# A change to a kernel

A Trainium2 kernel in raw Bass. Each change is traced through the code before it is run; then its result is given, and at the end why.

## The inputs

From the reference program:

~~~python
kernel_name = 'mk_decoder_preln_d4_seqx_r8_e74a7a'
~~~

The reference program's inputs, by name, type and shape:

~~~text
x: float32 [4, 512, 128]
ctx_1024: float32 [4, 32, 128]
mask_BxSxS2_bk0: bool [4, 512, 32]
mask_SxS2_ik1: int32 [512, 32]
L0_attn_ln1_g: float32 [128]
L0_attn_ln1_b: float32 [128]
L0_attn_wq: float32 [128, 128]
L0_attn_wk: float32 [128, 128]
L0_attn_wv: float32 [128, 128]
L0_attn_wo: float32 [128, 128]
L0_attn_ln2_g: float32 [128]
L0_attn_ln2_b: float32 [128]
L0_attn_w1: float32 [128, 512]
L0_attn_w2: float32 [512, 128]
L0_xattn_Wq: float32 [128, 128]
L0_xattn_Wkv: float32 [128, 256]
L0_xattn_Wproj: float32 [128, 128]
L0_xattn_bproj: float32 [128]
L0_ffn_gate_w: float32 [128, 8]
L0_ffn_gate_b: float32 [8]
L0_ffn_w1: float32 [8, 128, 1024]
L0_ffn_b1: float32 [8, 1024]
L0_ffn_w2: float32 [8, 512, 128]
L0_ffn_b2: float32 [8, 128]
L1_attn_rms_weight: float32 [128]
L1_attn_w_A: float32 [128, 128]
L1_attn_b_A: float32 [128]
L1_attn_w_x: float32 [128, 128]
L1_attn_w_sidegate: float32 [128, 128]
L1_attn_w_output: float32 [128, 128]
L1_attn_w_o: float32 [128, 128]
L1_xattn_Wq: float32 [128, 128]
L1_xattn_Wk: float32 [128, 128]
L1_xattn_Wv: float32 [128, 128]
L1_ffn_norm1_w: float32 [128]
L1_ffn_w1: float32 [512, 128]
L1_ffn_act_scale: float32 [1]
L1_ffn_act_bias: float32 [1]
L1_ffn_norm2_w: float32 [512]
L1_ffn_w2: float32 [128, 512]
L2_attn_qkv_w: float32 [3072, 128]
L2_attn_z_w: float32 [1024, 128]
L2_attn_b_w: float32 [8, 128]
L2_attn_a_w: float32 [8, 128]
L2_attn_conv_w: float32 [3072, 1, 4]
L2_attn_dt_bias: float32 [8]
L2_attn_A_log: float32 [8]
L2_attn_norm_w: float32 [128]
L2_attn_out_w: float32 [128, 1024]
L2_xattn_Wq: float32 [128, 128]
L2_xattn_bq: float32 [128]
L2_xattn_Wk: float32 [128, 128]
L2_xattn_bk: float32 [128]
L2_xattn_Wv: float32 [128, 128]
L2_xattn_bv: float32 [128]
L2_xattn_Wo: float32 [128, 128]
L2_xattn_bo: float32 [128]
L2_ffn_gate_w: float32 [64, 128]
L2_ffn_w_gate: float32 [64, 96, 128]
L2_ffn_w_up: float32 [64, 96, 128]
L2_ffn_w_down: float32 [64, 128, 96]
L3_attn_Wq: float32 [128, 128]
L3_attn_bq: float32 [128]
L3_attn_Wk: float32 [128, 128]
L3_attn_bk: float32 [128]
L3_attn_Wv: float32 [128, 128]
L3_attn_bv: float32 [128]
L3_attn_Wo: float32 [128, 128]
L3_attn_bo: float32 [128]
L3_attn_gamma: float32 [128]
L3_attn_beta: float32 [128]
L3_xattn_Wq: float32 [128, 128]
L3_xattn_bq: float32 [128]
L3_xattn_Wk: float32 [128, 128]
L3_xattn_bk: float32 [128]
L3_xattn_Wv: float32 [128, 128]
L3_xattn_bv: float32 [128]
L3_xattn_Wo: float32 [128, 128]
L3_xattn_bo: float32 [128]
L3_ffn_Wm: float32 [1536, 128]
L3_ffn_Wp: float32 [128, 1536]
L3_ffn_Wc1: float32 [32, 128]
L3_ffn_Wc2: float32 [1536, 32]
~~~

## The kernel

This version passes the check below. Parts that the changes do not touch are left out, as marked.

~~~python
import itertools
from contextlib import ExitStack, contextmanager
import numpy as np
import concourse.bass as bass
from concourse import mybir
ALU = mybir.AluOpType
ACT = mybir.ActivationFunctionType
AX = mybir.AxisListType
F32 = mybir.dt.float32
F32R = mybir.dt.float32r
BF16 = mybir.dt.bfloat16
I32 = mybir.dt.int32
B, S, D, M = 4, 512, 128, 32
T = B * S
P = 128
NT, TB = T // P, S // P
H, HD = 16, 8
LN_EXP = "natural_log_exp_and_others"
MAGIC = 12582912.0
BIG0_AT = 14336
EXPERT_GROUPS = ((0, 1), (2, 3))
SORTED = (max(len(g) for g in EXPERT_GROUPS) * 2 * S + 8 * (P - 1)) // P
counted = []
class Kit:
    pass
# ... lines 26 to 37 left out
def after(eng, sem, n):
    if n > 0:
        eng.wait_ge(sem, n)
# ... lines 41 to 47 left out
def sl(i, n=S):
    return slice(i * n, (i + 1) * n)
def norm(nc, k, src, dst, eps, inner=None, scaled=None, onto=None):
    with ExitStack() as mem, stage(nc, "centred squared var ln inv used ratio ln2 inv2 chain") as (block, s):
        sb = lambda n, w: mem.enter_context(nc.sbuf_tensor(f"{n}_{nc.next_id()}", [P, w], F32))
        sq, rs = sb("sq", 2 * S), sb("rs", 2 * S)
        tt = sb("tt", 2 * S) if inner else None
        xc, var = k.ps[0:4], k.ps[4:8]
# ... lines 56 to 59 left out
                    nc.tensor.matmul(xc[b][:, :], k.w["centre"], src[:, sl(b)], start=True, stop=True).then_inc(s["centred"], 1)
                if b:
                    pe.wait_ge(s["squared"], b)
                    nc.tensor.matmul(var[b - 1][:, :], k.mean, sq[:, sl((b - 1) % 2)], start=True, stop=True).then_inc(s["var"], 1)
# ... lines 64 to 113 left out
def l0_attention(nc, k, x, y, a, res):
    names = ("centred squared var ln inv gained y_ready a_ready k_tok v_tok q_feat kv den proj k_min k_exp k_phi v_copy q_min q_exp q_phi "
             "kv_mask log rec_ready o_ready done zeroed")
    with ExitStack() as mem, stage(nc, names) as (block, s):
        sb = lambda n, w: mem.enter_context(nc.sbuf_tensor(f"{n}_{nc.next_id()}", [P, w], F32))
        km, ke, vt, qm, qe, sq, rs, ts = ([sb(n, S) for _ in range(2)] for n in ("km", "ke", "vt", "qm", "qe", "sq", "rs", "ts"))
        o, rec, kvm, zm = sb("o", S), sb("rec", S), sb("kvm", P), sb("zm", P)
        xc, var, pk, pv, pq, pn, pd = k.ps[0:2], k.ps[2], k.ps[3], k.ps[4], k.ps[5], k.ps[6], k.ps[7]
# ... lines 122 to 130 left out
        def _(pe):
            def centre(b):
                after(pe, s["y_ready"], b - 1)
                nc.tensor.matmul(xc[b % 2], k.w["centre"], x[:, sl(b)], start=True, stop=True).then_inc(s["centred"], 1)
            def variance(b):
                pe.wait_ge(s["squared"], b + 1)
                after(pe, s["ln"], 2 * b)
                nc.tensor.matmul(var, k.mean, sq[b % 2][:, :], start=True, stop=True).then_inc(s["var"], 1)
            def project_in(b):
# ... lines 140 to 164 left out
            def project_out(b):
                pe.wait_ge(s["o_ready"], b + 1)
                pe.wait_ge(s["log"], b + 1)
                nc.tensor.matmul(po, k.w["L0_attn_wo"], o[:, :], start=True, stop=True).then_inc(s["proj"], 1)
# ... lines 169 to 186 left out
        def _(act):
# ... lines 188 to 191 left out
            def invert(b):
                r, t = rs[b % 2][:, :], ts[b % 2][:, :]
                act.wait_ge(s["var"], b + 1)
                after(act, s["y_ready"], b - 1)
                nc.scalar.activation(t, var, ACT.Ln, scale=1.0 + 1e-5, bias=k.eps[1e-10]).then_inc(s["ln"], 1)
                nc.scalar.activation(r, var, ACT.Ln, bias=k.eps[1e-5]).then_inc(s["ln"], 1)
                act.wait_ge(s["ln"], 2 * b + 2)
                nc.scalar.activation(t, t, ACT.Exp, scale=-0.5).then_inc(s["inv"], 1)
                nc.scalar.activation(r, r, ACT.Exp, scale=-0.5).then_inc(s["inv"], 1)
# ... lines 201 to 244 left out
                    nc.vector.tensor_tensor(res[:, sl(c)], y[:, sl(c)], po, ALU.add).then_inc(s["done"], 1)
# ... lines 246 to 263 left out
def l0_lookup_mlp(nc, k, res, y, x):
    C = 4
    N = B * C
    names = "centred squared var ln inv h_ready added up rounded limited grid act down done chain"
    with ExitStack() as mem, stage(nc, names) as (block, s):
        sb = lambda n, w: mem.enter_context(nc.sbuf_tensor(f"{n}_{nc.next_id()}", [P, w], F32))
        r, g = [sb("r", S) for _ in range(4)], [sb("g", S) for _ in range(4)]
        sq, rs = ([sb(n, S) for _ in range(2)] for n in ("sq", "rs"))
        w1, w2 = k.w["L0_attn_w1"], k.w["L0_attn_w2"]
        xc, var, up_bank, down_bank = k.ps[0:2], k.ps[2], k.ps[3:6], k.ps[6:8]
# ... lines 274 to 278 left out
        def _(pe):
            def centre(b):
                after(pe, s["h_ready"], b - 1)
                nc.tensor.matmul(xc[b % 2], k.w["centre"], res[:, sl(b)], start=True, stop=True).then_inc(s["centred"], 1)
            def variance(b):
                pe.wait_ge(s["squared"], b + 1)
                after(pe, s["ln"], b)
                nc.tensor.matmul(var, k.mean, sq[b % 2][:, :], start=True, stop=True).then_inc(s["var"], 1)
# ... lines 287 to 291 left out
                nc.tensor.matmul(down_bank[b % 2], w2[:, sl(c, P)], g[i % 4][:, :], start=c == 0, stop=c == C - 1).then_inc(s["down"], 1)
# ... lines 293 to 300 left out
                    nc.tensor.matmul(up_bank[i % 3], w1[:, sl(i % C, P)], y[:, sl(i // C)], start=True, stop=True).then_inc(s["up"], 1)
# ... lines 302 to 311 left out
        def _(act):
# ... lines 313 to 316 left out
            def invert(b):
                cur = rs[b % 2][:, :]
                act.wait_ge(s["var"], b + 1)
                after(act, s["h_ready"], b - 1)
                nc.scalar.activation(cur, var, ACT.Ln, bias=k.eps[1e-5]).then_inc(s["ln"], 1)
                act.wait_ge(s["ln"], b + 1)
                nc.scalar.activation(cur, cur, ACT.Exp, scale=-0.5).then_inc(s["inv"], 1)
            def centred_grid(i):
                cur = r[i % 4][:, :]
# ... lines 326 to 345 left out
        def _(dve):
# ... lines 347 to 354 left out
                nc.vector.tensor_tensor(x[:, sl(b)], x[:, sl(b)], down_bank[b % 2], ALU.add).then_inc(s["done"], 1)
            normed(0)
            for i in range(N + 1):
# ... lines 358 to 367 left out
                if i < N:
                    cur = r[i % 4][:, :]
# ... lines 370 to 390 left out
def cross_attention(nc, k, x, y, q, pre, names, biased, mask=None, terms=(), spare=False):
    G, scale = 4, HD ** -0.5
# ... lines 393 to 396 left out
    with ExitStack() as mem, stage(nc, sems) as (block, s):
        sb = lambda n, w, dt=F32: mem.enter_context(nc.sbuf_tensor(f"{n}_{nc.next_id()}", [P, w], dt))
        sq, rs, most, o = ([sb(n, S) for _ in range(2)] for n in ("sq", "rs", "most", "o"))
# ... lines 400 to 406 left out
        xc, var, qp, seen = k.ps[0:2], k.ps[2], k.ps[3], k.ps[4:8]
# ... lines 408 to 418 left out
        def _(pe):
            def centre(b):
                after(pe, s["y_ready"], b - 1)
                nc.tensor.matmul(xc[b % 2], k.w["centre"], x[:, sl(b)], start=True, stop=True).then_inc(s["centred"], 1)
# ... lines 423 to 433 left out
            def variance(b):
                pe.wait_ge(s["squared"], b + 1)
                after(pe, s["ln"], b)
                nc.tensor.matmul(var, k.mean, sq[b % 2][:, :], start=True, stop=True).then_inc(s["var"], 1)
# ... lines 438 to 492 left out
            def project_out(b):
                pe.wait_ge(s["normed"], b + 1)
                after(pe, s["done"], b)
                nc.tensor.matmul(out, wo, o[b % 2][:, :], start=True, stop=True).then_inc(s["proj"], 1)
# ... lines 497 to 562 left out
        def _(dve):
            own = k.w["own_head"].unsqueeze(1).unsqueeze(3).broadcast_to([P, B, G, M])
            ident = k.w["ident32"]
            def scaled(b):
# ... lines 567 to 590 left out
                nc.vector.scalar_tensor_tensor(out=x[:, sl(b)], in0=out, scalar=bo, in1=x[:, sl(b)], op0=ALU.add, op1=ALU.add).then_inc(s["done"], 1)
# ... lines 592 to 635 left out
def layer1(nc, k, x, y, a):
    cross_attention(nc, k, x, y, a, "L0_xattn_", ("Wq", "Wk", "Wv", "Wproj"), False, mask=k.mask0, terms=(-2.0 ** 100,), spare=True)
def layer7(nc, k, x, y, a):
    cross_attention(nc, k, x, y, a, "L2_xattn_", ("Wq", "Wk", "Wv", "Wo"), True, mask=k.mask2, terms=(2.0 ** 93, -2.0 ** 93, -80.0))
def layer10(nc, k, x, y, a):
# ... lines 641 to 652 left out
def three(nc, out, w_, data, cur, start, stop):
    (dh, dl), (ph, pl) = data, w_
# ... lines 655 to 661 stand in the diff
    firsts = [sum(limits[:g]) for g in range(len(EXPERT_GROUPS) + 1)]
    N, NB = firsts[-1], max(len(bs) for bs in blocks)
    group_of = lambda n: max(g for g in range(len(EXPERT_GROUPS)) if firsts[g] <= n)
    turns = -(-N // FOUR)
    FLIP_AT = (5, 7, 9, 11)
    pieces = [len({group_of(n) for n in range(FOUR * q, min(FOUR * q + FOUR, N))}) for q in range(turns)]
# ... lines 668 to 687 stand in the diff
        down_weights = k.big[:, BIG0_AT:BIG0_AT + G * C * P]
        sg, h = (lambda n, c: a[:, n % 2 * S + c * P:][:, 0:P]), (lambda n, c: a[:, 2 * S + n % 2 * S + c * P:][:, 0:P])
        xc, small, spots = k.ps[0:B], (k.ps[4], k.ps[7]), k.ps[5:7]
# ... lines 691 to 696 stand in the diff
                sp.wait_ge(s["mapped"], group_of(n) + 1)
                after(sp, s["hidden"], C * (n - SLOTS + 1))
                row = sp.value_load(first_row[0:1, n:n + 1], min_val=0, max_val=(G - 1) * P)
                sp.dma_start(ring(n), k.ap["experts"][bass.ds(row, P), :]).then_inc(s[f"w_{n % SLOTS}"], 16)
            def bring(q):
                for g in range(len(blocks)):
                    lo, hi = max(FOUR * q, firsts[g]), min(FOUR * (q + 1), firsts[g + 1])
                    if lo < hi:
                        sp.wait_ge(s[f"scattered_{g}"], 16 * 2 * len(blocks[g]))
                        src = rows_in[g][(lo - firsts[g]) * P:(hi - firsts[g]) * P, :].rearrange("(n p) d -> p n d", p=P)
                        sp.dma_start(k.big[:, lo * P:hi * P].rearrange("p (n d) -> p n d", d=D), src).then_inc(s[f"x_{q % 3}"], 16)
            def store(n):
                g = group_of(n)
                sp.wait_ge(s["evicted"], n + 1)
                sp.dma_start(rows_out[g][sl(n - firsts[g], P), :], out[:, sl(n % 4, P)]).then_inc(s[f"stored_{n % 4}"], 16)
            sp.dma_start(b2[0:G, :], k.ap["expert_bias"]).then_inc(s["bias_in"], 16)
            sp.wait_ge(k.cleared, 16 * len(EXPERT_GROUPS))
# ... lines 714 to 725 left out
        def _(pool):
            nc.gpsimd.iota(whole[:, 0:NB], pattern=[[P, NB]], base=0, channel_multiplier=0).then_inc(s["counted"], 1)
            nc.gpsimd.iota(whole[:, NB:], pattern=[[1, max(limits)]], base=0, channel_multiplier=0).then_inc(s["counted"], 1)
            pool.wait_ge(s["counted"], 2)
            nc.gpsimd.tensor_copy(number[:, :], whole[:, :]).then_inc(s["numbered"], 1)
            for bs, m in zip(blocks, oh):
                nc.gpsimd.memset(m[:, len(bs) * G:], 0.0).then_inc(s["zeroed"], 1)
            nc.gpsimd.tensor_copy(later_bf[:, :], k.w["key_later"]).then_inc(s["zeroed"], 1)
            nc.gpsimd.tensor_copy(ones_bf[:, :], k.ones).then_inc(s["zeroed"], 1)
            pool.wait_ge(k.cleared, 16 * len(EXPERT_GROUPS))
            for g, bs in enumerate(blocks):
                pool.wait_ge(s["placed"], g + 1)
                for t in bs:
# ... lines 739 to 750 stand in the diff
                for i in range(TB):
                    mm = nc.tensor.matmul(xc[b][:, sl(i, P)], x[:, sl(TB * b + i, P)], k.w["centre"], start=True, stop=True)
                mm.then_inc(s["centred"], 1)
            def score(g):
                pe.wait_ge(s["cg_ready"], 1)
                for t in blocks[g]:
                    mm = nc.tensor.matmul(small[g][:, sl(t, G)], x[:, sl(t, P)], cg[:, :], start=True, stop=True)
                mm.then_inc(s["logits"], 1)
            def place(g):
                n = len(blocks[g])
                pe.wait_ge(s["zeroed"], len(blocks) + 2)
# ... lines 762 to 766 left out
                mm.then_inc(s["positions"], 1)
            def turn(q):
# ... lines 769 to 772 left out
                mm.then_inc(s["turned"], 1)
            def inner(n):
# ... lines 775 to 781 left out
                mm.then_inc(s["gate"], 1)
# ... lines 783 to 785 left out
                mm.then_inc(s["up"], 1)
# ... lines 787 to 791 left out
            def down(n):
                pe.wait_ge(s["hidden"], C * (n + 1))
                after(pe, s["evicted"], n - 1)
                for c in range(C):
                    mm = nc.tensor.matmul(down_bank(n), h(n, c), down_weights[:, bass.ds(columns[n] + c * P, P)], start=c == 0, stop=c == C - 1)
                mm.then_inc(s["down"], 1)
            def flip(b):
                pe.wait_ge(s["weighed"], [b in group for group in EXPERT_GROUPS].index(True) + 1)
                after(pe, s["flat"], b)
# ... lines 801 to 815 stand in the diff
                for b in group:
                    centre(b)
                score(g)
            for g in range(len(EXPERT_GROUPS)):
                place(g)
            pe.wait_ge(s["placed"], len(EXPERT_GROUPS))
# ... lines 822 to 825 left out
            for n in range(N + 1):
                if n == 4 and len(blocks) > 1:
# ... lines 828 to 830 left out
                if n < N:
                    inner(n)
                if n:
# ... lines 834 to 843 stand in the diff
                act.wait_ge(s["centred"], b + 1)
                after(act, s["summed"], b - 1)
                nc.scalar.activation(sq[:, sl(b % 2)], xc[b], ACT.Square).then_inc(s["squared"], 1)
            def invert(g):
                r = mine(var, g, 1)
                act.wait_ge(s["summed"], EXPERT_GROUPS[g][-1] + 1)
                nc.scalar.activation(r, r, ACT.Ln, scale=1.0 / D, bias=k.eps[1e-5]).then_inc(s["rooted"], 1)
                act.wait_ge(s["rooted"], g + 1)
                nc.scalar.activation(r, r, ACT.Exp, scale=-0.5).then_inc(s["rs_ready"], 1)
# ... lines 853 to 855 left out
            def lay(q):
                act.wait_ge(s["turned"], q + 1)
                n = min(FOUR, N - FOUR * q) * P
                nc.scalar.activation(xt[:, q % 2 * S:][:, 0:n], k.ps[4][:, 0:n], ACT.Copy).then_inc(s["laid"], 1)
            def flat(b):
                act.wait_ge(s["flipped"], b + 1)
                nc.scalar.activation(w8t[0:G, sl(b)], k.ps[7][0:G, :], ACT.Copy).then_inc(s["flat"], 1)
            nc.scalar.preload_act_table_set(LN_EXP)
            act.wait_ge(s["folded"], 1)
            nc.scalar.activation(cg[:, :], k.ps[7][:, 0:G], ACT.Copy).then_inc(s["cg_ready"], 1)
# ... lines 866 to 883 left out
        def _(dve):
# ... lines 885 to 918 left out
            def locate(g):
# ... lines 920 to 939 left out
                nc.vector.tensor_scalar(first_row[0:1, firsts[g]:firsts[g] + lim], expert[0:1, 0:lim], float(P), None, ALU.mult).then_inc(s["mapped"], 1)
                nc.vector.tensor_scalar(first_col[0:1, 32 * g:32 * g + lim], expert[0:1, 0:lim], float(C * P), None, ALU.mult).then_inc(s["addressed"], 1)
# ... lines 942 to 945 left out
            def weigh(g):
# ... lines 947 to 953 left out
                link(pick(share, g, mine(w8, g)))
            def hidden(n):
                dve.wait_ge(s[f"w_{n % SLOTS}"], 16 * (n // SLOTS + 1))
                after(dve, s["down"], n - 1)
                dve.wait_ge(s["up"], n + 1)
                for c in range(C):
                    dve.wait_ge(s["silu"], C * n + c + 1)
                    nc.vector.scalar_tensor_tensor(out=h(n, c), in0=up_bank(n)[:, sl(c, P)], scalar=ring(n)[:, 8 * P + c:][:, 0:1], in1=sg(n, c), op0=ALU.add, op1=ALU.mult).then_inc(s["hidden"], 1)
            def evict(n):
# ... lines 963 to 980 stand in the diff
                choose(g)
                for b in group:
                    normed(b)
                locate(g)
            for g in range(len(EXPERT_GROUPS)):
                shifted(g)
            for n in range(N + 1):
                if n in (1, 3) and n // 2 < len(EXPERT_GROUPS):
                    weigh(n // 2)
                if n < N:
                    hidden(n)
# ... lines 992 to 1007 stand in the diff
        sb = lambda n, w_, p=P: mem.enter_context(nc.sbuf_tensor(f"{n}_{nc.next_id()}", [p, w_], F32))
        sq, rs, ts, fg, sd, gt, h = ([sb(n, S) for _ in range(2)] for n in ("sq", "rs", "ts", "fg", "sd", "gt", "h"))
        kt, v, p, mx = sb("kt", B * M), sb("v", B * D, M), [sb("p", 2 * TB * M) for _ in range(2)], sb("mx", 8 * TB)
        pt = [sb("pt", S, M) for _ in range(2)]
        xc, var, gate_bank, value_bank, out_bank = k.ps[0:2], k.ps[2], k.ps[3:5], k.ps[5], k.ps[6]
        key_bank, xc_again, var_again, q_bank = k.ps[7], (*k.ps[0:2], *k.ps[3:5]), (k.ps[2], k.ps[5]), (k.ps[7], k.ps[6])
        score_bank, turn_bank, sum_bank = k.ps[0:2], (k.ps[3], k.ps[4], k.ps[2], k.ps[5]), k.ps[6:8]
# ... lines 1015 to 1020 stand in the diff
        @block.tensor
        def _(pe):
            def centre(n):
                after(pe, s["y_ready"], n - 1)
                nc.tensor.matmul(xc[n % 2], k.w["centre"], x[:, sl(n)], start=True, stop=True).then_inc(s["centred"], 1)
            def variance(n):
                pe.wait_ge(s["squared"], n + 1)
                after(pe, s["ln"], logs(n))
                nc.tensor.matmul(var, k.mean, sq[n % 2][:, :], start=True, stop=True).then_inc(s["var"], 1)
            def gate(b, j, name):
# ... lines 1031 to 1033 left out
            def project_in(b):
                pe.wait_ge(s["a_ready"], b + 1)
                gate(b, 0, "w_output")
                after(pe, s["driven"], b)
                nc.tensor.matmul(value_bank, k.w["L1_attn_w_x"], a[:, sl(b)], start=True, stop=True).then_inc(s["value"], 1)
                gate(b, 1, "w_A")
                gate(b, 2, "w_sidegate")
            def project_out(b):
                pe.wait_ge(s["gated"], b + 1)
                if b == 0:
                    pe.wait_ge(s["vcopied"], 1)
                after(pe, s["summed"], b)
                nc.tensor.matmul(out_bank, k.w["L1_attn_w_o"], h[b % 2][:, :], start=True, stop=True).then_inc(s["proj"], 1)
# ... lines 1047 to 1052 left out
                nc.tensor.matmul(xc_again[b], k.w["centre"], x[:, sl(b)], start=True, stop=True).then_inc(s["centred"], 1)
            def variance_again(b):
# ... lines 1055 to 1057 left out
                nc.tensor.matmul(var_again[b % 2], k.mean, sq[b % 2][:, :], start=True, stop=True).then_inc(s["var"], 1)
            def queries(b):
                pe.wait_ge(s["y_ready"], B + b + 1)
                pe.wait_ge(s["summed"], B)
                pe.wait_ge(s["kcopied"], 1)
# ... lines 1063 to 1070 left out
            def turn(b):
                pe.wait_ge(s["weights"], b // 2 + 1)
                pe.wait_ge(s["y_ready"], 2 * B)
                for t in range(TB):
                    mm = nc.tensor.transpose(turn_bank[b][0:M, sl(t, P)], p[b // 2][:, sl(b % 2 * TB + t, M)], k.ident)
                mm.then_inc(s["turned"], 1)
            def outputs(b):
                pe.wait_ge(s["copied"], b + 1)
# ... lines 1079 to 1084 stand in the diff
            for b in range(B):
                mm = nc.tensor.matmul(out_bank[0:M, sl(b, D)], k.ctx[:, sl(b, M)], k.w["L1_xattn_Wv"], start=True, stop=True)
            mm.then_inc(s["values"], 1)
# ... lines 1088 to 1101 stand in the diff
            project_out(2)
            project_out(3)
            variance_again(0)
            variance_again(1)
            centre_again(2)
            centre_again(3)
# ... lines 1108 to 1124 left out
        def _(act):
# ... lines 1126 to 1129 left out
            def invert(n):
                r, t = rs[n % 2][:, :], ts[n % 2][:, :]
                act.wait_ge(s["var"], n + 1)
                after(act, s["y_ready"], n - 1)
                nc.scalar.activation(r, var, ACT.Ln, bias=k.eps[1e-5]).then_inc(s["ln"], 1)
                nc.scalar.activation(t, var, ACT.Ln, scale=1.0 + 1e-5, bias=k.eps[1e-10]).then_inc(s["ln"], 1)
                act.wait_ge(s["ln"], logs(n + 1))
                nc.scalar.activation(r, r, ACT.Exp, scale=-0.5).then_inc(s["inv"], 1)
                nc.scalar.activation(t, t, ACT.Exp, scale=-0.5).then_inc(s["inv"], 1)
            def sigmoids(b):
                after(act, s["gated"], b - 1)
                for j, (dst, bias) in enumerate(((sd, 0.0), (fg, k.w["L1_attn_b_A"]), (gt, 0.0))):
                    g = 3 * b + j
                    act.wait_ge(s["gates"], g + 1)
                    nc.scalar.activation(dst[b % 2][:, :], gate_bank[g % 2], ACT.Sigmoid, bias=bias).then_inc(s["sig"], 1)
# ... lines 1145 to 1161 left out
            def copy(b):
                act.wait_ge(s["turned"], b + 1)
                after(act, s["out"], b - 1)
                nc.scalar.activation(pt[b % 2][:, :], turn_bank[b][0:M, :], ACT.Copy).then_inc(s["copied"], 1)
            nc.scalar.preload_act_table_set(LN_EXP)
            square(0)
            square(1)
            invert(0)
            act.wait_ge(s["values"], 1)
            nc.scalar.activation(v[:, :], out_bank[0:M, :], ACT.Copy).then_inc(s["vcopied"], 1)
            invert(1)
            sigmoids(0)
# ... lines 1174 to 1183 stand in the diff
            square_again(1)
            invert_again(0)
# ... lines 1186 to 1201 left out
        def _(dve):
# ... lines 1203 to 1211 left out
            def scan(b):
                f, d, g, o = fg[b % 2][:, :], sd[b % 2][:, :], gt[b % 2][:, :], h[b % 2][:, :]
                dve.wait_ge(s["value"], b + 1)
                dve.wait_ge(s["sig"], 3 * b + 1)
                nc.vector.tensor_tensor(d, d, value_bank, ALU.mult).then_inc(s["driven"], 1)
                dve.wait_ge(s["driven"], b + 1)
                dve.wait_ge(s["sig"], 3 * b + 2)
                after(dve, s["proj"], b - 1)
                link(nc.vector.tensor_tensor_scan(o, f, d, 0.0, ALU.mult, ALU.add))
                dve.wait_ge(s["sig"], 3 * b + 3)
                nc.vector.tensor_tensor(o, o, g, ALU.mult).then_inc(s["gated"], 1)
            def add(b):
                dve.wait_ge(s["proj"], b + 1)
                dve.wait_ge(s["mixed"], b + 1)
                nc.vector.tensor_tensor(x[:, sl(b)], x[:, sl(b)], out_bank, ALU.add).then_inc(s["summed"], 1)
# ... lines 1227 to 1234 left out
            def weigh(pair):
                cur = tile(p[pair][:, :])
                dve.wait_ge(s["exps"], pair + 1)
                link(nc.vector.tensor_reduce(total(pair), cur, AX.X, ALU.add))
                link(nc.vector.reciprocal(total(pair), total(pair)))
                nc.vector.tensor_tensor(cur, cur, wide(total(pair)), ALU.mult).then_inc(s["weights"], 1)
            def finish(b):
                dve.wait_ge(s["out"], b + 1)
                nc.vector.tensor_tensor(x[:, sl(b)], x[:, sl(b)], sum_bank[b % 2], ALU.add).then_inc(s["done"], 1)
            dve.wait_ge(s["keys"], 1)
            nc.vector.tensor_copy(kt[:, :], key_bank[:, 0:B * M]).then_inc(s["kcopied"], 1)
            normed(0)
# ... lines 1247 to 1259 stand in the diff
            normed_again(2)
            shift(0)
# ... lines 1262 to 1267 left out
            dve.wait_ge(s["done"], B)
def layer5(nc, k, x, y, a):
    F, C, U, TU = 512, 4, NT // 2, 2
    W = TU * P
# ... lines 1272 to 1274 left out
    with ExitStack() as mem, stage(nc, names) as (block, s):
        sb = lambda n, w_, dt=F32: mem.enter_context(nc.sbuf_tensor(f"{n}_{nc.next_id()}", [P, w_], dt))
# ... lines 1277 to 1280 left out
        sq, f1, o = ([sb(n, w_) for _ in range(2)] for n, w_ in (("sq", S), ("f1", W), ("o", W)))
# ... lines 1282 to 1291 left out
        def _(pool):
            for u in range(U):
                after(pool, s["turned2"], TU * (u - 2))
                for t in range(TU):
                    cur = squares(u)[:, sl(t, F)]
# ... lines 1297 to 1303 left out
            def centre(b):
                after(pe, s["weighted"], b - 1)
                after(pe, s["squared"], b - 1)
                for t in range(TB):
                    mm = nc.tensor.matmul(xc[b % 2][:, sl(t, P)], x[:, sl(b * TB + t, P)], k.w["centre"], start=True, stop=True)
                mm.then_inc(s["centred"], 1)
# ... lines 1310 to 1347 left out
                        nc.tensor.matmul(p_h[t], q1t[u % 2][:, sl(t, P)], q1w[:, :], start=True, stop=True).then_inc(s["up"], 1)
# ... lines 1349 to 1357 left out
        def _(act):
# ... lines 1359 to 1363 left out
            def invert(g):
                act.wait_ge(s["summed"], 2 * (g + 1))
                nc.scalar.activation(half(r1, g), half(ss1, g), ACT.Ln, scale=1.0 / P, bias=k.eps[1e-5]).then_inc(s["log"], 1)
                return half(r1, g), s["inv"]
# ... lines 1368 to 1423 left out
        def _(dve):
            link = Chain(dve, s["chain"])
            def weighted(b):
                wide = k.w["L1_ffn_norm1_w"].unsqueeze(1).broadcast_to([P, TB, P])
                cur = a[:, sl(b)]
# ... lines 1429 to 1475 left out
            def round2(u):
                for t in range(TU):
                    cur = hw(u)[:, sl(t, F)]
# ... lines 1479 to 1482 left out
                nc.vector.tensor_tensor(xs, xs, p_back(u), ALU.add).then_inc(s["done"], 1)
# ... lines 1484 to 1511 left out
def layer8(nc, k, x, y, a):
    G, F, PAIRS, R, LAG = 64, 96, B // 2, 3, 3
# ... lines 1514 to 1517 left out
    N = len(units)
    names = ("centred squared var ln inv y_ready y_high y_low w_high w_low gate up silu even odd h high low down done logits shifted exps turned stored chain rep_0 rep_1 rep_2")
    table = nc.dram_tensor(f"routing_{nc.next_id()}", (G, T), F32).ap()
    with ExitStack() as mem, stage(nc, names) as (block, s):
        sb = lambda n, w_, dt=F32: mem.enter_context(nc.sbuf_tensor(f"{n}_{nc.next_id()}", [P, w_], dt))
# ... lines 1523 to 1527 left out
        sq, rs = ([rep[:, sl(2 * i + n)] for n in range(2)] for i in range(2))
        xc, var = k.ps[0:4], k.ps[4:6]
        scaled, spread_ = (lambda m: a[:, sl(m % 2)]), (lambda m: a[:, sl(2 + m % 2)])
# ... lines 1531 to 1537 left out
        loads, last = [0] * R, []
# ... lines 1539 to 1561 left out
        def _(pool):
            def split(m):
                j = m % J
                src = k.big[:, 0:3 * J * P].rearrange("p (w j e) -> p w j e", w=3, j=J)[:, :, j, :]
                high, low = (t[:, (m % 3) * 3 * P:][:, 0:3 * P].rearrange("p (w e) -> p w e", w=3) for t in (wh, wl))
                after(pool, s["down"], 2 * m - 4)
                nc.gpsimd.tensor_copy(high, src).then_inc(s["w_high"], 1)
                pool.wait_ge(s["w_high"], m + 1)
                nc.gpsimd.tensor_tensor(low, src, high.bitcast(F32), ALU.subtract).then_inc(s["w_low"], 1)
# ... lines 1571 to 1581 left out
        def _(pe):
            def centre(b):
                nc.tensor.matmul(xc[b], k.w["centre"], x[:, sl(b)], start=True, stop=True).then_inc(s["centred"], 1)
            def variance(b):
                pe.wait_ge(s["squared"], b + 1)
                after(pe, s["ln"], b - 1)
                nc.tensor.matmul(var[b % 2], k.mean, sq[b % 2], start=True, stop=True).then_inc(s["var"], 1)
# ... lines 1589 to 1625 left out
        def _(act):
# ... lines 1627 to 1632 left out
            def invert(b):
                act.wait_ge(s["var"], b + 1)
                after(act, s["y_ready"], b - 1)
                nc.scalar.activation(rs[b % 2], var[b % 2], ACT.Ln, bias=k.eps[1e-5]).then_inc(s["ln"], 1)
                act.wait_ge(s["ln"], b + 1)
                nc.scalar.activation(rs[b % 2], rs[b % 2], ACT.Exp, scale=-0.5).then_inc(s["inv"], 1)
# ... lines 1639 to 1714 left out
                nc.vector.tensor_tensor(x[:, sl(b)], x[:, sl(b)], sums(b), ALU.add).then_inc(s["done"], 1)
# ... lines 1716 to 1759 left out
def layer6(nc, k, x, y, a):
    HH = 8
    with ExitStack() as mem:
        sb = lambda n, w_, dt=F32: mem.enter_context(nc.sbuf_tensor(f"{n}_{nc.next_id()}", [P, w_], dt))
        g, beta, nbeta, gam, ngam, rest, tot = (sb(n, NT * HH) for n in ("g", "beta", "nbeta", "gam", "ngam", "rest", "tot"))
        W = HH * P
# ... lines 1766 to 1782 left out
def delta_rule(nc, k, x, y, bufs, g, beta, nbeta, gam, ngam, rest, tot, HH):
# ... lines 1784 to 1800 left out
    with stage(nc, names) as (block, s):
# ... lines 1802 to 1842 left out
        xc, var, ba_bank, sum_bank = (bank(4), bank(5)), (bank(7), bank(6)), bank(6), bank(7)
        sq, rs = ([bufs[n][0][:, sl(i)] for i in range(2)] for n in ("at", "vv"))
# ... lines 1845 to 1949 left out
            def centre(b):
                after(pe, s["y_ready"], b - 1)
                nc.tensor.matmul(xc[b % 2], k.w["centre"], x[:, sl(b)], start=True, stop=True).then_inc(s["centred"], 1)
            def variance(b):
                pe.wait_ge(s["squared"], b + 1)
                after(pe, s["ln"], b - 1)
                nc.tensor.matmul(var[b % 2], k.mean, sq[b % 2], start=True, stop=True).then_inc(s["var"], 1)
# ... lines 1957 to 2140 left out
            def invert(b):
                act.wait_ge(s["var"], b + 1)
                after(act, s["y_ready"], b - 1)
                nc.scalar.activation(rs[b % 2], var[b % 2], ACT.Ln, bias=k.eps[1e-5]).then_inc(s["ln"], 1)
                act.wait_ge(s["ln"], b + 1)
                nc.scalar.activation(rs[b % 2], rs[b % 2], ACT.Exp, scale=-0.5).then_inc(s["rooted"], 1)
# ... lines 2147 to 2262 left out
                    link(nc.vector.tensor_copy(after_r, k.w["after"]))
# ... lines 2264 to 2362 left out
        sb = lambda n, w, dt=F32: mem.enter_context(nc.sbuf_tensor(f"{n}_{nc.next_id()}", [P, w], dt))
# ... lines 2364 to 2371 left out
        xc, var = (k.ps[0], k.ps[1], k.ps[4], k.ps[5]), (k.ps[2], k.ps[3], k.ps[2], k.ps[3])
        out_xc, out_var = (k.ps[0], k.ps[1], k.ps[2], k.ps[7]), (k.ps[3], k.ps[4], k.ps[5], k.ps[6])
        sq, rs = ([pt[n][:, sl(d)] for d in range(2)] for n in range(2))
        out_sq, out_rs = ([y[:, sl(2 * n + d)] for d in range(2)] for n in range(2))
        LAST = 2 * B - 1
# ... lines 2377 to 2407 left out
            def centre(b):
                nc.tensor.matmul(xc[b], k.w["centre"], x[:, sl(b)], start=True, stop=True).then_inc(s["centred"], 1)
            def variance(b):
                pe.wait_ge(s["squared"], b + 1)
                after(pe, s["ln"], b - 1)
                nc.tensor.matmul(var[b], k.mean, sq[b % 2], start=True, stop=True).then_inc(s["var"], 1)
# ... lines 2414 to 2416 left out
                nc.tensor.matmul(out_xc[b], k.w["centre"], a[:, sl(b)], start=True, stop=True).then_inc(s["out_centred"], 1)
# ... lines 2418 to 2484 left out
            def project_out(b):
                pe.wait_ge(s["divided"], 2 * (b + 1))
                nc.tensor.matmul(k.ps[7], k.w["L3_attn_Wo_low"], o[0], start=True, stop=False)
                nc.tensor.matmul(k.ps[7], k.w["L3_attn_Wo_high"], o[1], start=False, stop=True).then_inc(s["proj"], 1)
# ... lines 2489 to 2549 left out
            def invert(b):
                act.wait_ge(s["var"], b + 1)
                after(act, s["y_ready"], b - 1)
                nc.scalar.activation(rs[b % 2], var[b], ACT.Ln, bias=k.eps[1e-5]).then_inc(s["ln"], 1)
                act.wait_ge(s["ln"], b + 1)
                nc.scalar.activation(rs[b % 2], rs[b % 2], ACT.Exp, scale=-0.5).then_inc(s["rooted"], 1)
# ... lines 2556 to 2698 left out
def layer11(nc, k, x, y, a):
    F, R, K, CAND, ROUNDS = 1536, 32, 512, 32, 6
    C, FEW = F // P, K // P
    wm, wp = k.big[:, 0:F], k.big[:, F:2 * F]
    per_step = "up act down out pooled r_ps r scores shifted exps counts reached turned count total decided".split()
    with ExitStack() as mem:
        sb = lambda n, w_, dt=F32, p=P: mem.enter_context(nc.sbuf_tensor(f"{n}_{nc.next_id()}", [p, w_], dt))
# ... lines 2706 to 2717 left out
        with stage(nc, sems) as (block, s):
            sq, rs = ([sb(n, S) for _ in range(2)] for n in ("sq", "rs"))
# ... lines 2720 to 2738 left out
            def _(pe):
                def centre(b):
                    after(pe, s["y_ready"], b - 1)
                    nc.tensor.matmul(xc[b % 2], k.w["centre"], x[:, sl(b)], start=True, stop=True).then_inc(s["centred"], 1)
                def variance(b):
                    pe.wait_ge(s["squared"], b + 1)
                    after(pe, s["ln"], b)
                    nc.tensor.matmul(var, k.mean, sq[b % 2][:, :], start=True, stop=True).then_inc(s["var"], 1)
                def up(b, c):
# ... lines 2748 to 2793 left out
            def _(act):
# ... lines 2795 to 2799 left out
                def invert(b):
                    r = rs[b % 2][:, :]
                    act.wait_ge(s["var"], b + 1)
                    after(act, s["y_ready"], b - 1)
                    nc.scalar.activation(r, var, ACT.Ln, bias=k.eps[1e-5]).then_inc(s["ln"], 1)
                    act.wait_ge(s["ln"], b + 1)
                    nc.scalar.activation(r, r, ACT.Exp, scale=-0.5).then_inc(s["inv"], 1)
# ... lines 2807 to 2865 left out
        def map_pe(pe, s, blocks):
            N = B * blocks
# ... lines 2868 to 3067 left out
def layer0(nc, k, x, y, a):
    with nc.sbuf_tensor(f"res_{nc.next_id()}", [P, T], F32) as res:
        l0_attention(nc, k, x, y, a, res)
        l0_lookup_mlp(nc, k, res, y, x)
def more_parts(parts, f, vec, kblocks, rows):
# ... lines 3073 to 3100 left out
    up = np.concatenate([wo[16:], wo[:16]])
# ... lines 3102 to 3119 left out
def more_arrays(arrays, f, kblocks):
# ... lines 3121 to 3128 left out
    rows_of = lambda e: np.concatenate([w1[e][:, wide:], w1[e][:, :wide], f("L0_ffn_b1")[e].reshape(-1, P).T], axis=1)
# ... lines 3130 to 3132 left out
    arrays["big2"] = np.concatenate([f("L2_ffn_" + n).reshape(-1, D).T for n in ("w_gate", "w_up")]
                                    + [kblocks(f("L2_ffn_w_down").transpose(0, 2, 1).reshape(-1, D))], axis=1)
# ... lines 3135 to 3142 stand in the diff
    parts = {}
    vec = lambda v: v.reshape(-1, P).T
    kblocks = lambda w: np.concatenate(np.split(w, w.shape[0] // P), axis=1)
# ... lines 3146 to 3179 left out
~~~

## The check

Each version is built for the chip and then run in the instruction-level simulator with its race detector on. The run must end, and the outputs must be finite and agree with the reference within bounds. A version can fail by a data race, a semaphore race, a deadlock, NaN or inf, wrong values, a read of memory that it has not written, or a refusal by the build. The simulator fills memory that was never written with NaN and refuses most reads of bytes that still belong to an earlier tile.

## Change 1, to the kernel above

~~~diff
--- before.py
+++ after.py
@@ -655,7 +655,7 @@
     nc.tensor.matmul(out, pl, dh[:, cur], start=start, stop=False)
     nc.tensor.matmul(out, ph, dl[:, cur], start=False, stop=False)
     return nc.tensor.matmul(out, ph, dh[:, cur], start=False, stop=stop)
-def layer2(nc, k, x, y, a):
+def layer2(nc, k, x, y, a, mem_after, late):
     G, C, SLOTS, FOUR, W_COLS = 8, 4, 4, 4, 8 * P + 8
     blocks = [[TB * b + i for b in group for i in range(TB)] for group in EXPERT_GROUPS]
     limits = [(len(bs) * 2 * P + G * (P - 1)) // P for bs in blocks]
@@ -668,20 +668,22 @@
     MIX_AT = {firsts[g + 1] + 13 + 5 * i: b for g, group in enumerate(EXPERT_GROUPS[:-1]) for i, b in enumerate(group) if firsts[g + 1] + 13 + 5 * i < N - 1}
     last = [b for b in range(B) if b not in MIX_AT.values()]
     names = ("bias_in counted numbered folded cg_ready zeroed centred squared summed rooted rs_ready logits chosen placed mapped addressed normed exps shifted weighed "
-             "positions turned laid gate up silu hidden down evicted flipped flat mixed joined done chain "
-             "w_0 w_1 w_2 w_3 scattered_0 scattered_1 x_0 x_1 x_2 stored_0 stored_1 stored_2 stored_3 got_0 got_1 got_2 got_3")
+             "positions turned laid gate up silu hidden down evicted flipped flat chain "
+             "w_0 w_1 w_2 w_3 scattered_0 scattered_1 x_0 x_1 x_2")
     rows_in, rows_out = k.sorted_rows, [nc.dram_tensor(f"results_{nc.next_id()}", (n * P, D), F32).ap() for n in limits]
+    where, share, b2, w8t, o = (mem_after.enter_context(nc.sbuf_tensor(f"{n}_{nc.next_id()}", [P, w_], dt)) for n, w_, dt in (("where", 2 * NT, I32), ("share", 2 * NT, F32), ("b2", P, F32), ("w8t", T, F32), ("o", 2 * S, F32)))
     with ExitStack() as mem, stage(nc, names) as (block, s):
         sb = lambda n, w_, dt=F32: mem.enter_context(nc.sbuf_tensor(f"{n}_{nc.next_id()}", [P, w_], dt))
-        cg, sq, var, b2, w8t = sb("cg", G), sb("sq", 2 * S), sb("var", NT), sb("b2", P), sb("w8t", T)
+        s = {**s, **late.s}
+        cg, sq, var = sb("cg", G), sb("sq", 2 * S), sb("var", NT)
         lg, d, rank, w8, mx, tot = (sb(n, c) for n, c in (("lg", NT * G), ("d", NT * G), ("rank", NT * G), ("w8", NT * G), ("mx", NT), ("tot", NT)))
         gt, eq, sel, at = sb("gt", NB * G * G), sb("eq", NB * G * G), sb("sel", 2 * NB * G), sb("at", NB * G)
         oh = [sb("oh", (len(bs) + 1) * G, BF16) for bs in blocks]
         later_bf, ones_bf = sb("later_bf", P, BF16), sb("ones_bf", P, BF16)
         full, need, shift, base = sb("full", G * NB), sb("need", G), sb("shift", G * G), sb("base", G)
         whole, number, passed, expert = sb("whole", NB + max(limits), I32), sb("number", NB + max(limits)), sb("passed", max(limits) * G), sb("expert", max(limits))
-        where, spot, first_row, first_col, share = sb("where", 2 * NT, I32), sb("spot", 2 * NT), sb("first_row", N, I32), sb("first_col", 32 * len(blocks), I32), sb("share", 2 * NT)
-        xt, out, o = sb("xt", 2 * S), sb("out", 4 * P), sb("o", 2 * S)
+        spot, first_row, first_col = sb("spot", 2 * NT), sb("first_row", N, I32), sb("first_col", 32 * len(blocks), I32)
+        xt, out = sb("xt", 2 * S), sb("out", 4 * P)
         tile = lambda n: k.big[:, sl(n, P)]
         ring = lambda n: k.big[:, N * P + n % SLOTS * W_COLS:][:, 0:W_COLS]
         found = lambda t, i: k.big[:, N * P + SLOTS * W_COLS + (t * 2 + i) * P:][:, 0:P]
@@ -691,6 +693,34 @@
         gate_bank, up_bank, down_bank = (lambda n: k.ps[2 * (n % 2)]), (lambda n: k.ps[2 * (n % 2) + 1]), (lambda n: k.ps[5 + n % 2][:, 0:P])
         by8 = lambda m: m.rearrange("p (t e) -> p t e", e=G)
         mine = lambda m, g, w_=G: m[:, blocks[g][0] * w_:(blocks[g][-1] + 1) * w_]
+        def collect(pool, b):
+            g = [b in group for group in EXPERT_GROUPS].index(True)
+            for slot in range(4):
+                pool.wait_ge(late.s[f"stored_{slot}"], 16 * len(range(slot, firsts[g + 1], 4)))
+            for t in range(TB * b, TB * b + TB):
+                for i in range(2):
+                    nc.gpsimd.indirect_dma_start(out=found(t, i), out_offset=None, in_=rows_out[g], in_offset=bass.IndirectOffsetOnAxis(where[:, i * NT + t:][:, 0:1], 0)).then_inc(late.s[f"got_{b}"], 16)
+        def join(pe, b):
+            pe.wait_ge(late.s["mixed"], b + 1)
+            after(pe, late.s["done"], b)
+            nc.tensor.matmul(k.ps[7], b2[0:G, :], w8t[0:G, sl(b)], start=True, stop=False)
+            for i in range(TB):
+                mm = nc.tensor.matmul(k.ps[7][:, sl(i, P)], o[:, b % 2 * S + i * P:][:, 0:P], k.ident, start=False, stop=i == TB - 1)
+            mm.then_inc(late.s["joined"], 1)
+        def mix(dve, b):
+            dve.wait_ge(late.s[f"got_{b}"], 16 * 2 * TB)
+            after(dve, late.s["joined"], b - 1)
+            for i in range(TB):
+                t = TB * b + i
+                cur = o[:, b % 2 * S + i * P:][:, 0:P]
+                nc.vector.tensor_scalar(cur, found(t, 0), share[:, t:t + 1], None, ALU.mult).then_inc(late.s["scaled"], 1)
+                dve.wait_ge(late.s["scaled"], t + 1)
+                mixed = nc.vector.scalar_tensor_tensor(out=cur, in0=found(t, 1), scalar=share[:, NT + t:][:, 0:1], in1=cur, op0=ALU.mult, op1=ALU.add)
+            mixed.then_inc(late.s["mixed"], 1)
+        def add(dve, b):
+            dve.wait_ge(late.s["joined"], b + 1)
+            nc.vector.tensor_tensor(x[:, sl(b)], x[:, sl(b)], k.ps[7], ALU.add).then_inc(late.s["done"], 1)
+        late.collect, late.join, late.mix, late.add, late.batches = collect, join, mix, add, last
         @block.sync
         def _(sp):
             def fetch(n):
@@ -739,12 +769,9 @@
                     pool.wait_ge(s["normed"], t // TB + 1)
                     for i in range(2):
                         nc.gpsimd.indirect_dma_start(out=rows_in[g], out_offset=bass.IndirectOffsetOnAxis(where[:, i * NT + t:][:, 0:1], 0), in_=y[:, sl(t, P)], in_offset=None).then_inc(s[f"scattered_{g}"], 16)
-            for g, bs in enumerate(blocks):
-                for slot in range(4):
-                    pool.wait_ge(s[f"stored_{slot}"], 16 * len(range(slot, firsts[g + 1], 4)))
-                for t in bs:
-                    for i in range(2):
-                        nc.gpsimd.indirect_dma_start(out=found(t, i), out_offset=None, in_=rows_out[g], in_offset=bass.IndirectOffsetOnAxis(where[:, i * NT + t:][:, 0:1], 0)).then_inc(s[f"got_{t // TB}"], 16)
+            for b in range(B):
+                if b not in last:
+                    collect(pool, b)
         @block.tensor
         def _(pe):
             def centre(b):
@@ -801,15 +828,6 @@
                 for i in range(TB):
                     mm = nc.tensor.transpose(k.ps[7][0:G, sl(i, P)], w8[:, sl(TB * b + i, G)], k.ident)
                 mm.then_inc(s["flipped"], 1)
-            def join(b):
-                pe.wait_ge(s["mixed"], b + 1)
-                pe.wait_ge(s["flat"], B)
-                pe.wait_ge(s["bias_in"], 16)
-                after(pe, s["done"], b)
-                nc.tensor.matmul(k.ps[7], b2[0:G, :], w8t[0:G, sl(b)], start=True, stop=False)
-                for i in range(TB):
-                    mm = nc.tensor.matmul(k.ps[7][:, sl(i, P)], o[:, b % 2 * S + i * P:][:, 0:P], k.ident, start=False, stop=i == TB - 1)
-                mm.then_inc(s["joined"], 1)
             columns = []
             nc.tensor.matmul(k.ps[7][:, 0:G], k.w["centre"], k.w["L0_ffn_gate_w"], start=True, stop=True).then_inc(s["folded"], 1)
             for g, group in enumerate(EXPERT_GROUPS):
@@ -834,10 +852,11 @@
                     down(n - 1)
                 if n in FLIP_AT:
                     flip(FLIP_AT.index(n))
+                if n == 20:
+                    pe.wait_ge(s["bias_in"], 16)
+                    pe.wait_ge(s["flat"], B)
                 if n - 1 in MIX_AT:
-                    join(MIX_AT[n - 1])
-            for b in last:
-                join(b)
+                    join(pe, MIX_AT[n - 1])
         @block.scalar
         def _(act):
             def square(b):
@@ -963,18 +982,6 @@
                 dve.wait_ge(s["down"], n + 1)
                 after(dve, s[f"stored_{n % 4}"], 16 * (n // 4))
                 nc.vector.tensor_copy(out[:, sl(n % 4, P)], down_bank(n)).then_inc(s["evicted"], 1)
-            def mix(b):
-                dve.wait_ge(s[f"got_{b}"], 16 * 2 * TB)
-                after(dve, s["joined"], b - 1)
-                for i in range(TB):
-                    t = TB * b + i
-                    cur = o[:, b % 2 * S + i * P:][:, 0:P]
-                    link(nc.vector.tensor_scalar(cur, found(t, 0), share[:, t:t + 1], None, ALU.mult))
-                    mixed = nc.vector.scalar_tensor_tensor(out=cur, in0=found(t, 1), scalar=share[:, NT + t:][:, 0:1], in1=cur, op0=ALU.mult, op1=ALU.add)
-                mixed.then_inc(s["mixed"], 1)
-            def add(b):
-                dve.wait_ge(s["joined"], b + 1)
-                nc.vector.tensor_tensor(x[:, sl(b)], x[:, sl(b)], k.ps[7], ALU.add).then_inc(s["done"], 1)
             for g, group in enumerate(EXPERT_GROUPS):
                 for b in group:
                     sum_squares(b)
@@ -992,16 +999,19 @@
                 if n:
                     evict(n - 1)
                 if n in MIX_AT:
-                    mix(MIX_AT[n])
+                    mix(dve, MIX_AT[n])
                 if n - 2 in MIX_AT:
-                    add(MIX_AT[n - 2])
-            for i, b in enumerate(last):
-                mix(b)
-                if i:
-                    add(last[i - 1])
-            add(last[-1])
-            dve.wait_ge(s["done"], B)
-def layers_3_and_4(nc, k, x, y, a):
+                    add(dve, MIX_AT[n - 2])
+            dve.wait_ge(s["evicted"], N)
+def layers_2_to_4(nc, k, x, y, a):
+    late = Kit()
+    names = "stored_0 stored_1 stored_2 stored_3 got_0 got_1 got_2 got_3 scaled mixed joined done"
+    late.s = {n: nc.alloc_semaphore(f"{n}_{nc.next_id()}") for n in names.split()}
+    with ExitStack() as mem:
+        layer2(nc, k, x, y, a, mem, late)
+        layers_3_and_4(nc, k, x, y, a, late)
+    counted.extend(late.s.values())
+def layers_3_and_4(nc, k, x, y, a, late):
     sems = ("centred squared var ln inv y_ready a_ready mixed keys values kcopied vcopied gates value sig driven gated proj summed "
             "q_ps q scores shifted exps weights turned copied out done chain")
     with ExitStack() as mem, stage(nc, sems) as (block, s):
@@ -1015,6 +1025,8 @@
         logs = lambda n: 2 * min(n, B) + max(n - B, 0)
         @block.gpsimd
         def _(pool):
+            for b in late.batches:
+                late.collect(pool, b)
             for b in range(B):
                 pool.wait_ge(s["y_ready"], b + 1)
                 nc.gpsimd.tensor_tensor(x[:, sl(b)], x[:, sl(b)], y[:, sl(b)], ALU.add).then_inc(s["mixed"], 1)
@@ -1079,6 +1091,10 @@
                 pe.wait_ge(s["q"], B)
                 after(pe, s["done"], b - 1)
                 nc.tensor.matmul(sum_bank[b % 2], v[:, sl(b, D)], pt[b % 2][:, :], start=True, stop=True).then_inc(s["out"], 1)
+            def late_rows(b):
+                pe.wait_ge(s["kcopied"], 1)
+                late.join(pe, b)
+                pe.wait_ge(late.s["done"], b + 1)
             centre(0)
             centre(1)
             nc.tensor.matmul(key_bank[:, 0:B * M], k.w["L1_xattn_Wk"], k.ctx, start=True, stop=True).then_inc(s["keys"], 1)
@@ -1088,14 +1104,16 @@
             variance(0)
             variance(1)
             project_in(0)
+            project_in(1)
+            project_out(0)
+            late_rows(2)
             centre(2)
-            project_in(1)
-            centre(3)
             variance(2)
-            project_out(0)
-            variance(3)
             project_out(1)
             project_in(2)
+            late_rows(3)
+            centre(3)
+            variance(3)
             project_in(3)
             centre_again(0)
             centre_again(1)
@@ -1174,10 +1192,11 @@
             sigmoids(1)
             nc.scalar.preload_act_table_set(LN_EXP)
             square(2)
+            invert(2)
+            sigmoids(2)
+            nc.scalar.preload_act_table_set(LN_EXP)
             square(3)
-            invert(2)
             invert(3)
-            sigmoids(2)
             sigmoids(3)
             nc.scalar.preload_act_table_set(LN_EXP)
             square_again(0)
@@ -1247,13 +1266,17 @@
             normed(1)
             scan(0)
             scan(1)
+            late.mix(dve, 2)
             add(0)
+            late.add(dve, 2)
+            add(1)
             normed(2)
-            add(1)
+            scan(2)
+            late.mix(dve, 3)
+            late.add(dve, 3)
+            add(2)
             normed(3)
-            scan(2)
             scan(3)
-            add(2)
             add(3)
             normed_again(0)
             normed_again(1)
@@ -3135,8 +3158,8 @@
     keys_first = lambda m: np.ascontiguousarray(np.tile(m.reshape(-1, M).T, (P // M, 1)))
     arrays["mask0"] = keys_first(f("mask_BxSxS2_bk0"))
     arrays["mask2"] = keys_first(f("mask_SxS2_ik1"))
-FIRST, LAST = 0, 11
-LAYERS = [layer0, layer1, layer2, layers_3_and_4, layer5, layer6, layer7, layer8, layer9, layer10, layer11]
+FIRST, LAST = 0, 10
+LAYERS = [layer0, layer1, layers_2_to_4, layer5, layer6, layer7, layer8, layer9, layer10, layer11]
 EPSILONS = (1e-5, 1e-8, 1e-6, -MAGIC, 1e-10)
 def layout(inputs):
     f = lambda n: np.asarray(inputs[n])
~~~

### Trace

1. The hunks in order.
   - `layer2` gains `mem_after, late`.
   - `where, share, b2, w8t, o` move to the outer stack. The semaphores stored_*, got_*, mixed, joined and done move to `late.s`, and `scaled` is new.
   - `collect`, `join`, `mix` and `add` become closures over `found` (k.big), `rows_out`, `o` and k.ps[7].
   - In layer 2 the pool collects only batches outside `last`. PE waits for bias_in and flat at n == 20. DVE ends on `evicted` N.
   - A wrapper `layers_2_to_4` allocates 12 semaphores.
   - In `layers_3_and_4` the pool collects late batches first, PE gets `late_rows`, and the PE, ACT and DVE orders all change.
   - The LAYERS list has ten entries and LAST is 10.

2. Constants. Each group has 8 blocks, so a limit is (8·256 + 8·127)//128 = 3064//128 = 23. This gives `firsts` = [0, 23, 46] and N = 46. `MIX_AT` = {36: 0, 41: 1}, both below 45, so `last` = [2, 3]. The literal `late_rows(2)` and `late_rows(3)` match it.

3. Is the `scaled` count right? `mix` waits `scaled >= t + 1`, and the mixes run 0, 1, 2, 3, so t goes 0..15 with one increment each. For t = 8 (b = 2), eight earlier increments plus its own make 9. The count holds, and the wait replaces `link` between the write and the read of `cur`.

4. Reuse of `o`. mix(2) waits joined ≥ 1, so join(0) has finished with half 0. mix(3) waits joined ≥ 2, so join(1) has finished with half 1. `join(2)` waits mixed ≥ 3 and done ≥ 2. All of these can be met.

5. The removed waits in `join` were flat ≥ B and bias_in ≥ 16. PE now takes both at n == 20, before the first join at n = 37. FLIP_AT ends at 11, so the flips come first, and DVE weighs at n = 1 and 3. No cycle appears there.

6. PSUM bank 7 in the later stage is `key_bank`. `late_rows` waits `kcopied` ≥ 1 before writing it, and then waits late done ≥ b + 1 before the following `centre(b)`. The x columns are therefore updated before they are centred. Operands are legal: PE writes PSUM, and DVE adds one PSUM input to one SBUF input.

7. What lives past the stage? `found` lies in k.big at 5888 + 4·1032 = 10016 up to 14112, below BIG0_AT. `out` stays in the inner stack, yet the waits on `stored_*` for group 1 are now in the next stage's pool program. The stores of n = 42..45 may still read `out` after its space is released.
   Inner bytes ahead of `out` come to about 18.3 KB. In the next stage, sq, rs, ts and fg fill 16384 bytes and the two `sd` tensors reach 20480. If the stack reuses the same start, `out` lies under `sd`.
   `sigmoids(0)` and `sigmoids(1)` write `sd` with no wait on `stored_*`. The DVE wait on `evicted` says nothing about the completion of these last stores' DMAs, and the Trainium skill's page "DMA: Bandwidth & Descriptors" says only the full semaphore count does. The tail of `sp` (lines 714 to 725) and the stage's exit are left out, so this race is possible but not proven.

8. Next, the order in `layers_3_and_4`.
   - PE: project_in(0), project_in(1), project_out(0), late_rows(2), centre(2), variance(2), project_out(1), project_in(2), late_rows(3), centre(3), variance(3), project_in(3), centre_again(0), centre_again(1), project_out(2).
   - DVE: normed(0), normed(1), scan(0), scan(1), late.mix(2), add(0), late.add(2), add(1), normed(2), scan(2), late.mix(3), late.add(3), add(2), normed(3), scan(3), add(3).

9. First trips. add(0) needs proj 1, from project_out(0) after gated 1; scan(0) gives that. late.add(2) needs joined 3, from late_rows(2) after mixed 3; late.mix(2) gives that. add(1) needs proj 2. PE gets there after variance(2), which needs squared 3 from ACT's square(2), after sigmoids(1). ACT's sigmoids(1) needs gates from project_in(1), already issued. This part proceeds.

10. Middle trips. normed(2) follows invert(2). project_in(2) needs a_ready 3 and driven 2, both reached. scan(2) completes with sigmoids(2). PE's late_rows(3) meets late.mix(3), then late.add(3). PE goes on to centre(3) and variance(3), and ACT to square(3) and invert(3).

11. Now add(2), which starts with `dve.wait_ge(s["proj"], b + 1)`, that is proj ≥ 3. The increments so far come from project_out(0) and project_out(1), making 2. The third is project_out(2), which PE issues only after `project_in(3)`. That begins with `pe.wait_ge(s["a_ready"], b + 1)`, so a_ready ≥ 4.

12. Who raises a_ready to 4? The body of `normed` is left out (lines 1203 to 1211). Batch 3's normalised data come from xc in PSUM and the `rs`/`ts` of invert(3), and normed(3) is the DVE step that consumes them. DVE issues it after add(2). Could the pool supply it instead? Pool cannot read PSUM and itself waits y_ready ≥ 4 for batch 3. ACT's unseen lines could in principle form `a`, but normed is the natural producer.
    The loop is then: DVE add(2) → proj 3 → PE project_out(2) → PE project_in(3) → a_ready 4 → DVE normed(3), queued behind add(2). The old order had `normed(3)` and `scan(3)` ahead of `add(2)`, which left this chain open. Both engines run their queues in order, so neither side gets past its wait.

13. Remaining places. ACT's new order, with an additional table preload between sigmoids(2) and square(3), is consistent. SBUF carried over is 128 + 128 + 512 + 8192 + 4096 = 13056 bytes; the total cannot be formed. `counted.extend` depends on lines left out.

14. Weighing. The cycle in steps 11 and 12 holds on every schedule, given that normed(3) feeds a_ready. The race on `out` in step 7 would occur earlier in the run but hangs on unseen lines. The forecast is that DVE stops in add(2) and PE in project_in(3), a deadlock.

Verdict before the run: it deadlocks (chance of passing: 5 in 100).

### Result

The version failed with a data race.

~~~text
RaceCondition: Single-core race (core 0)
WRITE(sd_6033) without proper synchronization with prior op READ(out_1515) that updates stored_0_1425 to 192, but this WRITE only waited on stored_0_1425 >= 176. The prior op is SDMA packets on HWDGE queue of SP (qSPDynamicHW) engines 0,1,2,3,4,5,6,7,8,9,10,11,12,13,14,15 (#112 on engine 0).
Prior Instruction I-2367 :  SP DMACopy wait:S[evicted_1472]>=45 out=[dt.float32@results_1438_set+344064:[[128, 128], [1, 128]]] in=[dt.float32@out_1515_set:[[512, 128], [1, 128]]] queue=qSPDynamicHW mode=Copy oob_is_err=True cce_op=AluOpType.bypass single_packet=False ant_dge_precooked=True  update:S[stored_0_1425]+=16
Current Instruction I-6329 : ACT Activation wait:S[gates_6006]>=1 out=[dt.float32@sd_6033_set:[[512, 128], [1, 512]]] in=[dt.float32@bank_set+1536:[[4096, 128], [1, 512]], 0, 1, 0] func=ActivationFunctionType.Sigmoid  update:S[sig_6008]++1
~~~

## Trying a fix

Step 7 found this race: `sd_6033` overlies `out_1515`, whose n = 44 store needs `stored_0` at 192, not the writer's 176. DVE must drain all four slots before release, with no added space. Steps 11 and 12 likely give a hidden deadlock; `add(2)` must follow `scan(3)`.

~~~diff
--- before.py
+++ after.py
@@ -1004,4 +1004,6 @@
                     add(dve, MIX_AT[n - 2])
             dve.wait_ge(s["evicted"], N)
+            for slot in range(4):
+                dve.wait_ge(s[f"stored_{slot}"], 16 * len(range(slot, N, 4)))
 def layers_2_to_4(nc, k, x, y, a):
     late = Kit()
@@ -1275,7 +1277,7 @@
             late.mix(dve, 3)
             late.add(dve, 3)
-            add(2)
             normed(3)
             scan(3)
+            add(2)
             add(3)
             normed_again(0)
~~~

The waits become 192, 192, 176 and 176, the exact totals of 46 stores. The 176 in the message is the DVE wait for n = 44, so DVE's waits reach ACT across the stage exit. With `normed(3)` and `scan(3)` first, PE can pass `project_in(3)` and issue `project_out(2)`. No space or semaphore is added. The remaining risk is a hidden race in left-out lines, on `k.big` or a PSUM bank; a pass is likely. Chance of passing: 82 in 100.

The patched version passed the check.

The run confirms that the patched version passes the simulator; it was not run on a chip. The waits cure the race by keeping `out` until its stores land. They give up the overlap of the last stores with the next stage; `out` in `mem_after` would keep it, so "DVE must drain all four slots before release" holds only while `out` stays in the inner stack, and even then another engine could wait if the reuse is ordered after it. "`add(2)` must follow `scan(3)`" is too strong: by the printed lines, following `normed(3)` suffices (not run). That deadlock rests on left-out lines, and no run tested its hunk alone.

## Why change 1 failed

The Trainium skill's page "DMA: Bandwidth & Descriptors" decides the case: a transfer is over only at its full semaphore count. Before the change, `dve.wait_ge(s["done"], B)` implied joined, mixed and got, and so the pool's waits on every `stored_*`; `evicted` implies none of the last ones. On a chip a late store could send sigmoid values to `results`, since nothing orders the two (not run).

The trace in hindsight. Step 7 found the exact fault but closed it as "possible but not proven", and step 14 put it behind the deadlock while saying it "would occur earlier in the run". The printed hunks already showed that the `done` wait, a printed chain covering group 1's last stores, had been replaced. By step 7's byte count, without padding, the first `sd` covers 84 bytes of `out` and the second all the rest.

Step 14 says the cycle "holds on every schedule" given that `normed(3)` feeds `a_ready`, which step 12 only infers. The cycle is likely real, but the failing run stopped before it. The patched version does not have it: DVE issues `normed(3)` ahead of `add(2)`, so `a_ready` can reach 4 before proj 3 is needed. The semaphore counts in steps 3, 4, 9 and 11 recount correctly.

To carry over. When a stage's final wait is replaced by a weaker one, list every DMA the old wait covered and check that the space of each buffer it reads or writes is reused only by work ordered after its full completion count. A race whose bytes can be reused early in the next stage ranks ahead of a deadlock deeper in that stage.
